# Pool-queue pacing of the token scatter into expert slots, and interleaving the second group's scatter with the return of first-group results

A Trainium2 kernel in raw Bass, reviewed for correctness before it was run.

## The reference

~~~python
import numpy as np
import jax
import jax.numpy as jnp
def _softmax(x, axis=-1):
    return jax.nn.softmax(x, axis=axis)
def _gelu(x):
    return jax.nn.gelu(x, approximate=True)
def _silu(x):
    return jax.nn.silu(x)
def _sigmoid(x):
    return jax.nn.sigmoid(x)
def _layernorm(x, axis=-1, eps=1e-05):
    m = jnp.mean(x, axis=axis, keepdims=True)
    v = jnp.var(x, axis=axis, keepdims=True)
    return (x - m) / jnp.sqrt(v + eps)
def _scatter_add(tgt, idx, src, axis=0):
    return tgt.at[idx].add(src)
def _segment_sum(src, seg, n):
    return jax.ops.segment_sum(src, seg, n)
kernel_name = 'mk_seq_postln_d1_jaxref_r8_83b021'
def setup_inputs(seed: int=0):
    np.random.seed(seed)
    _w = jnp.asarray
    def _L0_attn_setup():
        import jax, jax.numpy as jnp
        import numpy as np
        B, S, D = (4, 256, 128)
        def _xavier(key, shape):
            bound = float(np.sqrt(6.0 / (shape[0] + shape[1])))
            return jax.random.uniform(key, shape, dtype=jnp.float32, minval=-bound, maxval=bound)
        key = jax.random.key(seed)
        k0, k1, k2, k3 = jax.random.split(key, 4)
        return {'embeddings': jax.random.normal(k0, (B, S, D), dtype=jnp.float32), 'W_Q': _xavier(k1, (D, D)), 'W_K': _xavier(k2, (D, D)), 'W_V': _xavier(k3, (D, D))}
    _L0_attn_in = _L0_attn_setup()
    def _L0_ffn_setup():
        import jax, jax.numpy as jnp
        import numpy as np
        TOP_K = 2
        TEMP = 0.9
        EPS = 1e-05
        B, S, D, F, E = (2, 256, 128, 512, 8)
        def _moe_forward(x, gate_w, gate_b, w1, b1, w2, b2, ln_g, ln_b):
            logits = (x @ gate_w + gate_b) / TEMP
            topk_vals, topk_idx = jax.lax.top_k(logits, TOP_K)
            keep = jax.nn.one_hot(topk_idx, E, dtype=jnp.bool_).any(-2)
            masked = jnp.where(keep, logits, -jnp.inf)
            gate_probs = jax.nn.softmax(masked, axis=-1)
            h = jnp.einsum('bsd,edf->bsef', x, w1) + b1
            h = jax.nn.gelu(h, approximate=False)
            expert_out = jnp.einsum('bsef,efd->bsed', h, w2) + b2
            out = jnp.einsum('bse,bsed->bsd', gate_probs, expert_out)
            mu = out.mean(-1, keepdims=True)
            var = out.var(-1, keepdims=True)
            out = (out - mu) / jnp.sqrt(var + EPS) * ln_g + ln_b
            return out
        key = jax.random.key(seed)
        ks = jax.random.split(key, 4)
        scale_in = 1.0 / np.sqrt(D)
        scale_ff = 1.0 / np.sqrt(F)
        return {'x': jax.random.normal(ks[0], (B, S, D), jnp.float32), 'gate_w': jax.random.normal(ks[1], (D, E), jnp.float32) * scale_in, 'gate_b': jnp.zeros((E,), jnp.float32), 'w1': jax.random.normal(ks[2], (E, D, F), jnp.float32) * scale_in, 'b1': jnp.zeros((E, F), jnp.float32), 'w2': jax.random.normal(ks[3], (E, F, D), jnp.float32) * scale_ff, 'b2': jnp.zeros((E, D), jnp.float32), 'ln_g': jnp.ones((D,), jnp.float32), 'ln_b': jnp.zeros((D,), jnp.float32)}
    _L0_ffn_in = _L0_ffn_setup()
    _d = {'L0_attn_embeddings': _L0_attn_in['embeddings'], 'L0_attn_W_Q': _L0_attn_in['W_Q'], 'L0_attn_W_K': _L0_attn_in['W_K'], 'L0_attn_W_V': _L0_attn_in['W_V'], 'L0_ffn_gate_w': _L0_ffn_in['gate_w'], 'L0_ffn_gate_b': _L0_ffn_in['gate_b'], 'L0_ffn_w1': _L0_ffn_in['w1'], 'L0_ffn_b1': _L0_ffn_in['b1'], 'L0_ffn_w2': _L0_ffn_in['w2'], 'L0_ffn_b2': _L0_ffn_in['b2'], 'L0_ffn_ln_g': _L0_ffn_in['ln_g'], 'L0_ffn_ln_b': _L0_ffn_in['ln_b']}
    _x0 = _d['L0_attn_embeddings']
    _d['L0_attn_embeddings'] = jax.random.normal(jax.random.fold_in(jax.random.key(seed), 1), (8, 512, 128), dtype=_x0.dtype)
    del _x0
    return _d
def reference(L0_attn_embeddings, L0_attn_W_Q, L0_attn_W_K, L0_attn_W_V, L0_ffn_gate_w, L0_ffn_gate_b, L0_ffn_w1, L0_ffn_b1, L0_ffn_w2, L0_ffn_b2, L0_ffn_ln_g, L0_ffn_ln_b):
    def _L0_attn_ref(embeddings, W_Q, W_K, W_V):
        import jax, jax.numpy as jnp
        import numpy as np
        B, S, D = (4, 256, 128)
        def _xavier(key, shape):
            bound = float(np.sqrt(6.0 / (shape[0] + shape[1])))
            return jax.random.uniform(key, shape, dtype=jnp.float32, minval=-bound, maxval=bound)
        _, seq_len, d = embeddings.shape
        Q = embeddings @ W_Q
        K = embeddings @ W_K
        V = embeddings @ W_V
        scale = 1.0 / jnp.sqrt(jnp.float32(d))
        scores = jnp.einsum('bqd,bkd->bqk', Q, K) * scale
        causal = jnp.tril(jnp.ones((seq_len, seq_len), dtype=bool))
        scores = jnp.where(causal[None, :, :], scores, -jnp.inf)
        probs = jax.nn.softmax(scores, axis=-1)
        return jnp.einsum('bqk,bkd->bqd', probs, V)
    def _L0_ffn_ref(x, gate_w, gate_b, w1, b1, w2, b2, ln_g, ln_b):
        import jax, jax.numpy as jnp
        import numpy as np
        TOP_K = 2
        TEMP = 0.9
        EPS = 1e-05
        B, S, D, F, E = (2, 256, 128, 512, 8)
        def _moe_forward(x, gate_w, gate_b, w1, b1, w2, b2, ln_g, ln_b):
            logits = (x @ gate_w + gate_b) / TEMP
            topk_vals, topk_idx = jax.lax.top_k(logits, TOP_K)
            keep = jax.nn.one_hot(topk_idx, E, dtype=jnp.bool_).any(-2)
            masked = jnp.where(keep, logits, -jnp.inf)
            gate_probs = jax.nn.softmax(masked, axis=-1)
            h = jnp.einsum('bsd,edf->bsef', x, w1) + b1
            h = jax.nn.gelu(h, approximate=False)
            expert_out = jnp.einsum('bsef,efd->bsed', h, w2) + b2
            out = jnp.einsum('bse,bsed->bsd', gate_probs, expert_out)
            mu = out.mean(-1, keepdims=True)
            var = out.var(-1, keepdims=True)
            out = (out - mu) / jnp.sqrt(var + EPS) * ln_g + ln_b
            return out
        return _moe_forward(x, gate_w, gate_b, w1, b1, w2, b2, ln_g, ln_b)
    x = L0_attn_embeddings
    x = _layernorm(x + _L0_attn_ref(x, L0_attn_W_Q, L0_attn_W_K, L0_attn_W_V), axis=-1)
    x = _layernorm(x + _L0_ffn_ref(x, L0_ffn_gate_w, L0_ffn_gate_b, L0_ffn_w1, L0_ffn_b1, L0_ffn_w2, L0_ffn_b2, L0_ffn_ln_g, L0_ffn_ln_b), axis=-1)
    return x
_drawn_inputs = setup_inputs
def setup_inputs(seed=0):
    import zlib
    import numpy as np
    out = dict(_drawn_inputs(seed))
    spreads = {'L0_ffn_gate_b': (0.0, 0.1),
     'L0_ffn_b1': (0.0, 0.1),
     'L0_ffn_b2': (0.0, 0.1),
     'L0_ffn_ln_g': (1.0, 0.2),
     'L0_ffn_ln_b': (0.0, 0.1)}
    factors = {}
    for name, (base, spread) in spreads.items():
        noise = np.random.default_rng([zlib.crc32(name.encode()), seed]).standard_normal(out[name].shape)
        drawn = base * np.exp(spread * noise) if base else spread * noise
        out[name] = jnp.asarray(drawn.astype(out[name].dtype))
    for name, factor in factors.items():
        out[name] = (out[name] * factor).astype(out[name].dtype)
    return out
~~~

## The kernel before

This version passed the check below.

Parts that the change does not touch are left out, as marked.

~~~python
from contextlib import ExitStack
import concourse.bass as bass
from concourse import mybir
F32 = mybir.dt.float32
F16 = mybir.dt.float16
BF16 = mybir.dt.bfloat16
I32 = mybir.dt.int32
U32 = mybir.dt.uint32
U8 = mybir.dt.uint8
ALU = mybir.AluOpType
ACT = mybir.ActivationFunctionType
AX = mybir.AxisListType
P = 128
GROUPS = (4, 4)
UNROLL = 16
LAG = 2
TEMPERATURE = 0.9
EPS = 1e-5
WSCALE = 64.0
MASKED = -1e30
RSQRT_MAGIC = float(0x5F3759DF)
def moe_block(nc, emb, W_Q, W_K, W_V, gate_w, gate_b, w1, b1, w2, b2, ln_g, ln_b, out):
    B, S, D = emb.shape
    E, _, F = w1.shape
    TB = S // P
    NT = B * TB
    N = NT * P
    FC = F // P
    TOPK = 2
    SCALE = float(D) ** -0.5
    assert D == P and TB == 4 and sum(GROUPS) == B and E == 8 and GROUPS[0] == E // 2
    group_tiles, group_first, group_b0 = [], [], []
    for g, nb in enumerate(GROUPS):
        group_first.append(sum(group_tiles))
        group_b0.append(sum(GROUPS[:g]))
        group_tiles.append(nb * TB * TOPK + E - 1)
    J = sum(group_tiles)
    BODIES = -(-J // UNROLL)
    LAST = J - (BODIES - 1) * UNROLL
    JP = BODIES * UNROLL
    PREFILL = JP // B
    assert JP % B == 0
    SPLIT = group_first[1] // UNROLL
    ROW = D + 2
    GATE, BACK = D, D + 1
    slots = nc.dram_tensor("slots", [JP * P, ROW], F32, kind="Internal").ap()
    returned = nc.dram_tensor("returned", [TOPK * N + JP * P, D], F32, kind="Internal").ap()
    ctx = ExitStack()
    with ctx:
        def sb(name, shape, dt=F32):
            return ctx.enter_context(nc.sbuf_tensor(name, shape, dt))
        def sem(name):
            return ctx.enter_context(nc.semaphore(name))
        ident = sb("ident", [P, P])
        ident_h = sb("ident_h", [P, P], F16)
        ident_b = sb("ident_b", [P, P], BF16)
        mask = sb("mask", [P, P], BF16)
        before = sb("before", [P, P], F16)
        ones_h = sb("ones_h", [P, P], F16)
        ones = sb("ones", [P, 64])
        unused = sb("unused", [P, 1])
        expert_id = sb("expert_id", [P, E])
        wscale = sb("wscale", [P, 1])
        tile_start = sb("tile_start", [1, max(group_tiles)])
        wq, wk, wv = (sb(n, [P, D]) for n in ("wq", "wk", "wv"))
        wqkT = sb("wqkT", [P, 2 * D])
        mqk = sb("mqk", [P, D])
        x_in = sb("x_in", [P, TB, D])
        x_res = sb("x_res", [P, TB, D])
        xT = sb("xT", [P, S])
        gT = sb("gT", [P, S])
        v = sb("v", [P, TB, D])
        OFF = [P * i * (i + 1) // 2 for i in range(TB + 1)]
        probs = sb("probs", [P, OFF[TB]])
        probsT = sb("probsT", [P, OFF[TB]])
        negmax = sb("negmax", [P, NT])
        rowsum = sb("rowsum", [P, NT])
        rinv = sb("rinv", [P, TB])
        z = sb("z", [P, TB, D])
        stats = sb("stats", [P, TB, 6])
        moments = sb("moments", [P, TB, 2])
        rstd, shift = sb("rstd", [P, TB]), sb("shift", [P, TB])
        var, square = sb("var", [P, TB]), sb("square", [P, TB])
        xn = sb("xn", [P, TB, D])
        xnT = sb("xnT", [P, S])
        x1 = sb("x1", [P, NT, D])
        gw = sb("gw", [P, E])
        gb = sb("gb", [P, E])
        lng = sb("lng", [P, D])
        lnb = sb("lnb", [P, D])
        logits = sb("logits", [P, TB, E])
        top = sb("top", [P, TB, E])
        topi = sb("topi", [P, TB, E], U32)
        gap = sb("gap", [P, NT])
        egap = sb("egap", [P, NT])
        p1 = sb("p1", [P, NT])
        chosen = sb("chosen", [P, TOPK, NT, E], F16)
        NG = max(GROUPS) * TB * TOPK
        counts = sb("counts", [P, 2 * NG * E])
        running = sb("running", [P, 1 + NG, E])
        place = sb("place", [P, NG, E])
        padded_i = sb("padded_i", [P, E], I32)
        padded = sb("padded", [P, E])
        ends = sb("ends", [P, E])
        base = sb("base", [P, E])
        slot_f = sb("slot_f", [P, NG])
        slot_of = sb("slot_of", [P, len(GROUPS), NG], U32)
        HB = 4
        passed = sb("passed", [1, max(group_tiles), E])
        passed_n = sb("passed_n", [1, max(group_tiles)])
        expert_of = sb("expert_of", [1, LAG + J + 2], I32)
        rows = sb("rows", [P, TOPK, NT, ROW])
        W = 2 * F
        wf = sb("wf", [P, 2, W])
        PART = 2 * W + P
        experts = sb("experts", [P, E * PART], F16)
        BW, LO = F + D, 32
        bias_f = sb("bias_f", [LO + E, BW])
        bias_t = sb("bias_t", [LO + E, BW], F16)
        bias = sb("bias", [P, BW], F16)
        y_low = sb("y_low", [P, HB, D])
        slot_x = sb("slot_x", [P, HB, D])
        slot_meta = sb("slot_meta", [P, JP, 2])
        slot_xT = sb("slot_xT", [P, 2, 2 * P], F16)
        h = sb("h", [P, 2, F])
        hh, hl = sb("hh", [P, HB, F], F16), sb("hl", [P, HB, F], F16)
        y = sb("y", [P, JP, ROW])
        FULL = GROUPS[0] * TB // 2
        HALF, MOST = FULL // 2, FULL * 3 // 4
        assert GROUPS[1] == GROUPS[0]
        SETS = [(t0, t0 + FULL, t0 // (2 * FULL)) for t0 in range(0, NT, FULL)]
        TA = group_b0[1] * TB
        SUM_FROM = BODIES - 2
        assert TA == UNROLL
        pair = [rows[:, k, :, 0:D] for k in range(TOPK)]
        sum_stats = sb("sum_stats", [P, NT, 6])
        sum_moments = sb("sum_moments", [P, NT, 2])
        sum_var, sum_tmp = sb("sum_var", [P, NT]), sb("sum_tmp", [P, NT])
        sum_rstd, sum_shift = sb("sum_rstd", [P, NT]), sb("sum_shift", [P, NT])
        bank = [ctx.enter_context(nc.psum_tensor(f"bank{i}", [P, 512], F32)) for i in range(8)]
        A0, A1, S01, S2, S3, T0, T1, O = bank
        score = [S01[:, 0:P], S01[:, P:3 * P], S2[:, 0:3 * P], S3[:, 0:4 * P]]
        psT, psH, psY = (A0, A1), (S2, S3), (T0, T1, O, S01)
        def prefix_psum(g):
            return (A1, S01)[g][:, 0:2 * TOPK * GROUPS[g] * TB * E]
        const_ready = sem("const_ready")
        ones_ready = sem("ones_ready")
        w_loaded = sem("w_loaded")
        small_loaded = sem("small_loaded")
        x_in_loaded = sem("x_in_loaded")
        x_res_loaded = sem("x_res_loaded")
        ew_loaded = [sem(f"ew_loaded{k}") for k in range(2)]
        prefilled = sem("prefilled")
        wT_psum, wT_ready = sem("wT_psum"), sem("wT_ready")
        m_psum, m_ready = sem("m_psum"), sem("m_ready")
        xT_psum, xT_ready = sem("xT_psum"), sem("xT_ready")
        g_psum, g_ready = sem("g_psum"), sem("g_ready")
        v_psum, v_ready = sem("v_psum"), sem("v_ready")
        scores_psum, negmax_ready = sem("scores_psum"), sem("negmax_ready")
        probs_ready = sem("probs_ready")
        pT_psum, pT_ready = sem("pT_psum"), sem("pT_ready")
        attn_psum, attn_read = sem("attn_psum"), sem("attn_read")
        xn_ready, xnT_psum, xnT_ready = sem("xn_ready"), sem("xnT_psum"), sem("xnT_ready")
        rstd_ready, high_ready = sem("rstd_ready"), sem("high_ready")
        halves_ready, x1_kept = sem("halves_ready"), sem("x1_kept")
        rows_copied = [sem(f"rows_copied{g}") for g in range(len(GROUPS))]
        logits_psum, logits_read = sem("logits_psum"), sem("logits_read")
        chosen_ready = sem("chosen_ready")
        route_psum, route_read = sem("route_psum"), sem("route_read")
        egap_ready = sem("egap_ready")
        dispatch_ready, numbers_ready = sem("dispatch_ready"), sem("numbers_ready")
        dispatched = [sem(f"dispatched{g}") for g in range(len(GROUPS))]
        ws_ready = sem("ws_ready")
        wh_ready, wl_ready = sem("wh_ready"), sem("wl_ready")
        bias_loaded, bias_ready = sem("bias_loaded"), sem("bias_ready")
        slot_loaded = [sem(f"slot_loaded{s}") for s in range(HB)]
        meta_loaded = sem("meta_loaded")
        wait_held = sem("wait_held")
        slotT_psum, slotT_ready = sem("slotT_psum"), sem("slotT_ready")
        h_psum, gelu_ready, h_split = sem("h_psum"), sem("gelu_ready"), sem("h_split")
        y_psum, y_low_ready, y_ready = sem("y_psum"), sem("y_low_ready"), sem("y_ready")
        y_returned = [sem(f"y_returned{g}") for g in range(len(GROUPS))]
        pair_loaded = [sem(f"pair_loaded{i}") for i in range(len(SETS))]
        moments_ready = [sem(f"moments_ready{i}") for i in range(len(SETS))]
        normed = [sem(f"normed{i}") for i in range(len(SETS))]
        x1_ready, scaled, added = sem("x1_ready"), sem("scaled"), sem("added")
        summed = [sem(f"summed{i}") for i in range(len(SETS))]
        res_ready, stored = [sem(f"res_ready{i}") for i in range(len(SETS))], sem("stored")
        rest_ready = sem("rest_ready")
        pairs_added = sem("pairs_added")
        NCONST, FIRST_CONST = 14, 7
        UNITS = 3
        UNIT = [(0, 1), (2,), (3,)]
        block = ctx.enter_context(nc.Block())
        emb_t = emb.rearrange("b (t p) d -> b p t d", p=P)
        def halves_of(b):
            return rows[:].bitcast(F16)[:, 0, bass.ds(b * TB, TB), :]
        def load_pair(engine, i, t0, t1):
            for k in range(TOPK):
                engine.dma_start(pair[k][:, t0:t1, :],
                                 returned[k * N + t0 * P:k * N + t1 * P, :].rearrange("(t p) d -> p t d", p=P)).then_inc(pair_loaded[i], 16)
        def wf_chunks(k):
            return wf[:, k, :].rearrange("p (c d) -> p c d", d=P)
        def chunks(e, low):
            return experts[:, bass.ds(e * PART, 2 * W)].rearrange("p (c k d) -> p c k d", k=2, d=P)[:, :, low, :]
        @block.sync
        def _(sp):
            def batch(x, b):
                return x[b] if isinstance(b, int) else x[bass.ds(b, 1)].rearrange("a p t d -> (a p) t d")
            def prefill(b):
                sp.dma_start(slots[bass.ds(b * (PREFILL * P), PREFILL * P), :].rearrange("(j p) w -> p j w", p=P),
                             y[:, bass.ds(b * PREFILL, PREFILL), :]).then_inc(prefilled, 16)
            def keep_x1(b):
                sp.wait_ge(xn_ready, b + 1)
                sp.dma_start(x1[:, bass.ds(b * TB, TB), :], xn[:]).then_inc(x1_kept, 16)
            def copy_rows(b, group):
                tiles = bass.ds(b * TB, TB)
                sp.wait_ge(halves_ready, b + 1)
                sp.dma_start(rows[:, 1, tiles, 0:D], rows[:, 0, tiles, 0:D]).then_inc(rows_copied[group], 16)
            def load_x_in(b):
                sp.wait_ge(xT_psum, b)
                sp.dma_start(x_in[:], batch(emb_t, b)).then_inc(x_in_loaded, 16)
            def load_x_res(b):
                sp.wait_ge(attn_read, b)
                sp.dma_start(x_res[:], batch(emb_t, b)).then_inc(x_res_loaded, 16)
            def load_experts(pair):
                for k in range(2):
                    e = 2 * pair + k
                    if not isinstance(e, int) or e >= 2:
                        sp.wait_ge(wl_ready, e - 1)
                    sp.dma_start(wf[:, k, 0:F], w1[bass.ds(e, 1)].rearrange("a p f -> (a p) f")).then_inc(ew_loaded[k], 16)
                    sp.dma_start(wf[:, k, F:W].rearrange("p (c d) -> p c d", c=FC),
                                 w2[bass.ds(e, 1)].rearrange("a (c p) d -> p (a c) d", p=P)).then_inc(ew_loaded[k], 16)
            def beside_step(b, group, experts=False):
                load_x_in(b + 2)
                if experts:
                    load_experts(b)
                keep_x1(b - 1)
                prefill(b)
                load_x_res(b + 1)
                copy_rows(b - 1, group)
            sp.dma_start(x_in[:], emb_t[0]).then_inc(x_in_loaded, 16)
            sp.dma_start(wq[:], W_Q).then_inc(w_loaded, 16)
            sp.dma_start(wk[:], W_K).then_inc(w_loaded, 16)
            sp.dma_start(wv[:], W_V).then_inc(w_loaded, 16)
            sp.dma_start(x_res[:], emb_t[0]).then_inc(x_res_loaded, 16)
            load_experts(0)
            sp.dma_start(gw[:], gate_w).then_inc(small_loaded, 16)
            for row, src, n in ((gb, gate_b, E), (lng, ln_g, D), (lnb, ln_b, D)):
                sp.dma_start(row[:], src.rearrange("(a e) -> a e", a=1).broadcast_to([P, n])).then_inc(small_loaded, 16)
            for r in (0, LO):
                sp.dma_start(bias_f[r:r + E, 0:F], b1).then_inc(bias_loaded, 16)
                sp.dma_start(bias_f[r:r + E, F:BW], b2).then_inc(bias_loaded, 16)
            load_x_in(1)
            load_x_in(2)
            load_x_res(1)
            sp.wait_ge(const_ready, NCONST)
            prefill(0)
            with sp.Fori(1, E // 2) as b:
                beside_step(b, 0, experts=True)
            for b in range(E // 2, GROUPS[0] + 1):
                beside_step(b, 0)
            for b in range(GROUPS[0] + 1, B - 2):
                beside_step(b, 1)
            keep_x1(B - 3)
# ... lines 266 to 271 left out
            keep_x1(B - 1)
            for g in range(len(GROUPS)):
                sp.wait_ge(dispatched[g], 16 * TOPK * GROUPS[g] * TB)
                i0, i1 = ((0, SPLIT), (SPLIT, BODIES))[g]
                def load_meta(i):
# ... lines 277 to 320 left out
        def _(pe):
# ... lines 322 to 407 left out
            def prefix_sums(g):
                pe.wait_ge(chosen_ready, group_b0[g] + GROUPS[g])
                t0, n = group_b0[g] * TB, GROUPS[g] * TB
                picked = chosen[:, :, t0:t0 + n, :].rearrange("p k t e -> p k (t e)")
                for k, weights in enumerate((before, ones_h)):
# ... lines 413 to 427 left out
            ROUTE_AT = group_b0[1] + 1
# ... lines 429 to 510 left out
        def _(act):
# ... lines 512 to 569 left out
            def gate_exp(g):
                t0, n = group_b0[g] * TB, GROUPS[g] * TB
                act.wait_ge(chosen_ready, group_b0[g] + GROUPS[g])
                nc.scalar.activation(egap[:, t0:t0 + n], gap[:, t0:t0 + n], ACT.Exp,
                                     scale=1.0 / TEMPERATURE).then_inc(egap_ready, 1)
# ... lines 575 to 585 left out
            ROUTE_AT = group_b0[1] + 1
# ... lines 587 to 642 left out
        def _(dve):
# ... lines 644 to 738 left out
            ROUTE_LINKS = 14
            def assign_link(g, q):
                v = nc.vector
                t0, n, nt, j0 = group_b0[g] * TB, GROUPS[g] * TB, group_tiles[g], LAG + group_first[g]
                m, w = TOPK * n, TOPK * n * E
                by_row = "p (a e) -> p a e"
# ... lines 745 to 768 left out
                        v.tensor_tensor(place_k, place_k, chosen[:, k, t0:t0 + n, :], ALU.mult)
                    dve.wait_ge(egap_ready, g + 1)
                    v.tensor_scalar(gate_p, q_, WSCALE, WSCALE, ALU.mult, ALU.add)
                elif q == 9:
                    v.reciprocal(gate_p, gate_p)
                    v.tensor_reduce(slot_f[:, 0:m], place_, AX.X, ALU.add)
                elif q == 10:
                    v.tensor_copy(rows[:, 0, t0:t0 + n, GATE], gate_p)
                    v.tensor_tensor(rows[:, 1, t0:t0 + n, GATE], gate_p, q_, ALU.mult)
                    v.tensor_scalar(slot_of[:, g, 0:m], slot_f[:, 0:m], float(group_first[g] * P), None,
                                    ALU.add).then_inc(dispatch_ready, 1)
                elif q == 11:
                    v.tensor_tensor(passed[:, 0:nt, :],
                                    tile_start[:, 0:nt].rearrange("p (t a) -> p t a", a=1).broadcast_to([1, nt, E]),
                                    ends[0:1, :].rearrange(by_row, a=1).broadcast_to([1, nt, E]), ALU.is_ge)
                elif q == 12:
                    v.tensor_reduce(passed_n[:, 0:nt], passed[:, 0:nt, :], AX.X, ALU.add)
                else:
                    v.tensor_scalar(expert_of[:, j0:j0 + nt], passed_n[:, 0:nt], float(E - 1), None, ALU.min).then_inc(numbers_ready, 1)
            nc.vector.memset(running[:, 0, :], 0.0)
            nc.vector.memset(ones[:], 1.0).then_inc(ones_ready, 1)
            dve.wait_ge(ones_ready, 1)
            maxima(0)
            ROUTE_AT = group_b0[1] + 1
            dve.wait_ge(small_loaded, 64)
            dve.wait_ge(const_ready, NCONST)
            split_biases()
            step(0, first=True)
            with dve.Fori(1, ROUTE_AT) as b:
                step(b)
            for q in range(ROUTE_LINKS):
                assign_link(0, q)
                dve.drain()
            with dve.Fori(ROUTE_AT, B - 1) as b:
                step(b)
            step(B - 1, last=True)
            low_halves(B - 1)
            norm_and_choose(B, norm=False)
            assign_link(1, 0)
            dve.drain()
            def split(i, s, sums=(), before=(), chain=None, route=None):
                dve.wait_ge(gelu_ready, i * UNROLL + (s + 1))
                nc.vector.tensor_copy(hh[:, s % HB, :], h[:, s % 2, :])
                if chain is not None and chain < LINKS:
                    moments_link(chain, 0, TA)
                if route is not None:
                    assign_link(1, route)
                dve.drain()
                nc.vector.tensor_tensor(hl[:, s % HB, :], h[:, s % 2, :], hh[:, s % HB, :], ALU.subtract).then_inc(h_split, 1)
                for t in before:
                    nc.vector.bn_aggr(sum_moments[:, t, :], sum_stats[:, t, :])
                for t in sums:
                    dve.wait_ge(pairs_added, t // 2 + 1)
                    nc.vector.bn_stats(sum_stats[:, t, :], pair[0][:, t, :])
            def weigh(j, s):
                tile = bass.ds(j, 1)
                flat = "p a d -> p (a d)"
                dve.wait_ge(y_low_ready, j + 1)
                nc.vector.scalar_tensor_tensor(out=y[:, tile, 0:D].rearrange(flat), in0=psY[s % HB][:, 0:D],
                                               scalar=slot_meta[:, tile, 0:1].rearrange(flat), in1=y_low[:, s % HB, :],
                                               op0=ALU.mult, op1=ALU.add).then_inc(y_ready, 1)
            def tiles_of(s):
                done = max(s - LAG, 0) + max(s - UNROLL + LAG, 0)
                return range(done, done + (s >= LAG) + (s >= UNROLL - LAG))
            def body(i, first=False, last=False, sums=False):
                dve.wait_ge(meta_loaded, (i + 1) * 16)
                for s in range(LAST if last else UNROLL):
                    if sums:
                        split(i, s, tiles_of(s), tiles_of(s - 1))
                    elif last:
                        split(i, s, before=tiles_of(UNROLL - 1) if s == 0 else (), chain=s if s > 1 else None)
                    else:
                        split(i, s, route=2 * s + 1 if first and 2 * s + 1 < ROUTE_LINKS else None)
                    if not first or s >= LAG:
                        weigh(i * UNROLL + (s - LAG), (s - LAG) % UNROLL)
                    if first and 2 * s + 2 < ROUTE_LINKS:
                        assign_link(1, 2 * s + 2)
                        dve.drain()
            LINKS = 12
            def moments_link(q, t0, t1):
                rstd_, var_, tmp_ = sum_rstd[:, t0:t1], sum_var[:, t0:t1], sum_tmp[:, t0:t1]
                one = "p (t a) -> p t a"
                if q < 2:
                    half = (t0 + t1) // 2
                    for t in (range(t0, half), range(half, t1))[q]:
                        nc.vector.bn_aggr(sum_moments[:, t, :], sum_stats[:, t, :])
                elif q == 2:
                    nc.vector.tensor_scalar(var_.rearrange(one, a=1), sum_moments[:, t0:t1, 1:2], EPS, None, ALU.add)
                elif q < LINKS - 1:
                    rsqrt_step(q - 3, rstd_, var_, tmp_)
                else:
                    for i, (u0, u1, g) in enumerate(SETS):
                        if t0 <= u0 and u1 <= t1:
                            nc.vector.scalar_tensor_tensor(out=sum_shift[:, u0:u1].rearrange(one, a=1), in0=sum_moments[:, u0:u1, 0:1],
                                                           scalar=-1.0, in1=sum_rstd[:, u0:u1].rearrange(one, a=1),
                                                           op0=ALU.mult, op1=ALU.mult).then_inc(moments_ready[i], 1)
            body(0, first=True)
            with dve.Fori(1, SUM_FROM) as i:
                body(i)
            body(SUM_FROM, sums=True)
            body(BODIES - 1, last=True)
            for s in range(LAG):
                weigh(J - LAG + s, (J - LAG + s) % UNROLL)
            def moments_of(t0, t1):
                for t in range(t0, t1):
                    nc.vector.bn_stats(sum_stats[:, t, :], pair[0][:, t, :])
                for q in range(LINKS):
                    if q != 1:
                        dve.drain()
                    moments_link(q, t0, t1)
            def normalise(i, second, first, end):
                t0 = SETS[i][0]
                for t in range(t0 + first, t0 + end):
                    m = nc.vector.tensor_scalar(pair[second][:, t, :], pair[0][:, t, :], sum_moments[:, t, 0:1],
                                                sum_rstd[:, t:t + 1], ALU.subtract, ALU.mult)
                return m
            def times_ln_g(i, first, end):
                t0 = SETS[i][0]
                z_ = pair[0][:, t0 + first:t0 + end, :]
                nc.vector.tensor_tensor(z_, z_, lng[:].rearrange("p (a d) -> p a d", a=1).broadcast_to([P, end - first, D]), ALU.mult)
            def plus_residual(i, first, end):
                t0 = SETS[i][0]
                z_ = pair[0][:, t0 + first:t0 + end, :]
                nc.vector.tensor_tensor(z_, z_, x1[:, t0 + first:t0 + end, :], ALU.add)
            first_, a1, b0, b1 = SETS
            normalise(0, 0, MOST, FULL)
            dve.drain()
            dve.wait_ge(normed[0], 3)
            dve.wait_ge(x1_ready, 1)
            times_ln_g(0, 0, FULL)
            dve.drain()
            plus_residual(0, 0, FULL)
            dve.drain()
            moments_of(first_[0], first_[1])
            dve.wait_ge(pair_loaded[2], 16 * TOPK)
            nc.vector.tensor_tensor(pair[0][:, b0[0]:b0[1], :], pair[0][:, b0[0]:b0[1], :], pair[1][:, b0[0]:b0[1], :], ALU.add)
            dve.drain()
            dve.wait_ge(summed[1], 1)
            moments_of(a1[0], b0[1])
            dve.wait_ge(added, 1)
            moments_of(b1[0], b1[1])
            dve.drain()
            normalise(3, 0, HALF, FULL)
            dve.drain()
            times_ln_g(3, HALF, FULL)
            dve.wait_ge(normed[3], 1)
            times_ln_g(3, 0, HALF)
            dve.drain()
            plus_residual(3, 0, FULL)
            dve.drain()
            dve.wait_ge(summed[2], 1)
            moments_of(b0[0], b1[1])
            dve.drain()
            normalise(3, 1, 0, HALF).then_inc(res_ready[3], 1)
            normalise(3, 1, HALF, FULL).then_inc(res_ready[3], 1)
            normalise(2, 1, MOST, FULL).then_inc(rest_ready, 1)
        @block.gpsimd
        def _(pool):
            made = sem("made")
            g = nc.gpsimd
            g.memset(ident[:], 0.0).then_inc(made, 1)
            g.memset(wscale[:], WSCALE).then_inc(const_ready, 1)
            g.memset(mask[:], 0.0).then_inc(made, 1)
            g.memset(before[:], 1.0).then_inc(made, 1)
            g.memset(ones_h[:], 1.0).then_inc(const_ready, 1)
            pool.wait_ge(made, 3)
            g.affine_select(out=ident[:], in_=ident[:], compare_op=ALU.not_equal, fill=1.0, base=0,
                            pattern=[[-1, P]], channel_multiplier=1).then_inc(const_ready, 1)
            g.affine_select(out=mask[:], in_=mask[:], compare_op=ALU.is_ge, fill=MASKED, base=0,
                            pattern=[[-1, P]], channel_multiplier=1).then_inc(const_ready, 1)
            g.affine_select(out=before[:], in_=before[:], compare_op=ALU.is_gt, fill=0.0, base=0,
                            pattern=[[1, P]], channel_multiplier=-1).then_inc(const_ready, 1)
            pool.wait_ge(const_ready, 5)
            g.tensor_copy(ident_h[:], ident[:]).then_inc(const_ready, 1)
            g.tensor_copy(ident_b[:], ident[:]).then_inc(const_ready, 1)
            g.iota(expert_id[:], [[1, E]], base=0, channel_multiplier=0, allow_small_or_imprecise_dtypes=True).then_inc(const_ready, 1)
            g.iota(tile_start[:], [[P, max(group_tiles)]], base=0, channel_multiplier=0,
                   allow_small_or_imprecise_dtypes=True).then_inc(const_ready, 1)
            g.iota(rows[:, :, :, BACK].bitcast(I32), [[N, TOPK], [P, NT]], base=0, channel_multiplier=1).then_inc(const_ready, 1)
            g.memset(y[:], 0.0).then_inc(made, 1)
            pool.wait_ge(made, 4)
            g.iota(y[:, :, BACK].bitcast(I32), [[P, JP]], base=TOPK * N, channel_multiplier=1).then_inc(const_ready, 1)
            g.memset(expert_of[:], 0).then_inc(const_ready, 1)
            g.memset(bias[:], 0.0).then_inc(const_ready, 1)
            by_expert = experts[:].rearrange("p (e m) -> p e m", e=E)[:, :, 2 * W:PART]
            g.memset(by_expert, 0.0).then_inc(made, 1)
            pool.wait_ge(made, 5)
            g.affine_select(out=by_expert, in_=by_expert, compare_op=ALU.not_equal, fill=1.0, base=0,
                            pattern=[[-1, E], [0, P]], channel_multiplier=1).then_inc(made, 1)
            pool.wait_ge(made, 6)
            g.affine_select(out=by_expert, in_=by_expert, compare_op=ALU.not_equal, fill=1.0, base=-LO,
                            pattern=[[-1, E], [0, P]], channel_multiplier=1).then_inc(const_ready, 1)
            def split_experts(pair):
                for k in range(2):
                    pool.wait_ge(ew_loaded[k], pair * 32 + 32)
                    g.tensor_tensor(wf[:, k, :], wf[:, k, :], wscale[:].broadcast_to([P, W]), ALU.mult).then_inc(ws_ready, 1)
                for k in range(2):
                    e = 2 * pair + k
                    pool.wait_ge(wh_ready, e + 1)
                    g.tensor_tensor(chunks(e, 1), wf_chunks(k), chunks(e, 0), ALU.subtract).then_inc(wl_ready, 1)
            def dispatch(gr, t0, t1):
                n = GROUPS[gr] * TB
                for t in range(t0, t1):
                    for k in range(TOPK):
                        c = k * n + t
                        g.indirect_dma_start(slots, bass.IndirectOffsetOnAxis(ap=slot_of[:, gr, c:c + 1], axis=0),
                                             rows[:, k, group_b0[gr] * TB + t, :], None).then_inc(dispatched[gr], 16)
            with pool.Fori(0, E // 2) as p:
                split_experts(p)
            pool.wait_ge(dispatch_ready, 1)
            pool.wait_ge(prefilled, 16 * -(-group_tiles[0] // PREFILL))
            pool.wait_ge(rows_copied[0], 16 * GROUPS[0])
            dispatch(0, 0, GROUPS[0] * TB)
            def give_back(j0, j1, gr):
                for j in range(j0, j1):
                    pool.wait_ge(y_ready, j + 1)
                    g.indirect_dma_start(returned, bass.IndirectOffsetOnAxis(ap=slot_meta[:, j, 1:2].bitcast(U32), axis=0),
                                         y[:, j, 0:D], None).then_inc(y_returned[gr], 16)
            pool.wait_ge(x1_kept, 16 * B)
            for b in range(B):
                x1_b = x1[:, b * TB:(b + 1) * TB, :]
                ins = g.tensor_tensor(x1_b, x1_b, lnb[:].rearrange("p (a d) -> p a d", a=1).broadcast_to([P, TB, D]), ALU.add)
            ins.then_inc(x1_ready, 1)
            EARLY = 2
            give_back(0, EARLY, 0)
            pool.wait_ge(dispatch_ready, 2)
            pool.wait_ge(prefilled, 16 * B)
            pool.wait_ge(rows_copied[1], 16 * GROUPS[1])
            dispatch(1, 0, GROUPS[1] * TB)
            give_back(EARLY, group_first[1], 0)
            sums_at = SUM_FROM * UNROLL - 1
            give_back(group_first[1], sums_at, 1)
            for u in range(TA // 2):
                give_back(sums_at + u, sums_at + u + 1, 1)
                for n in range(2):
                    if 2 * u == SETS[n][0]:
                        pool.wait_ge(pair_loaded[n], 16 * TOPK)
                two = slice(2 * u, 2 * u + 2)
                g.tensor_tensor(pair[0][:, two, :], pair[0][:, two, :], pair[1][:, two, :], ALU.add).then_inc(pairs_added, 1)
            give_back(sums_at + TA // 2, J, 1)
            for n, i in enumerate((1, 2)):
                t0, t1, _ = SETS[i]
                z_ = pair[0][:, t0:t1, :]
                pool.wait_ge(normed[i], 1)
                g.tensor_tensor(z_, z_, lng[:].rearrange("p (a d) -> p a d", a=1).broadcast_to([P, t1 - t0, D]),
                                ALU.mult).then_inc(scaled, 1)
                pool.wait_ge(scaled, n + 1)
                g.tensor_tensor(z_, z_, x1[:, t0:t1, :], ALU.add).then_inc(summed[i], 1)
                if n == 0:
                    t0, t1, _ = SETS[3]
                    pool.wait_ge(pair_loaded[3], 16 * TOPK)
                    g.tensor_tensor(pair[0][:, t0:t1, :], pair[0][:, t0:t1, :], pair[1][:, t0:t1, :], ALU.add).then_inc(added, 1)
_INS = ["L0_attn_embeddings", "L0_attn_W_Q", "L0_attn_W_K", "L0_attn_W_V", "L0_ffn_gate_w", "L0_ffn_gate_b",
        "L0_ffn_w1", "L0_ffn_b1", "L0_ffn_w2", "L0_ffn_b2", "L0_ffn_ln_g", "L0_ffn_ln_b"]
def kernel(**inputs):
    import numpy as _np
    import concourse.bacc as _bacc
    from concourse import mybir as _mybir
    from concourse.bass_utils import run_bass_kernel_spmd as _run
    nc = _bacc.Bacc("TRN2", target_bir_lowering=False, num_devices=1)
    arrays, args = {}, []
    for name in _INS:
        a = _np.ascontiguousarray(inputs[name])
        arrays[f"in_{name}_dram"] = a
        args.append(nc.dram_tensor(f"in_{name}_dram", a.shape, _mybir.dt.from_np(a.dtype), kind="ExternalInput").ap())
    shape = arrays["in_L0_attn_embeddings_dram"].shape
    args.append(nc.dram_tensor("out_0_dram", shape, _mybir.dt.float32, kind="ExternalOutput").ap())
    moe_block(nc, *args)
    r = _run(nc, [arrays], core_ids=[0])
    return r.results[0]["out_0_dram"]
~~~

## The change

The Pool queue issues two kinds of indirect DMA: `dispatch`, which scatters token rows into expert slots, and `give_back`, which returns finished expert rows. The change spaces the dispatch DMAs by running a short `memset` of `PAUSE` elements into a scratch row before each one. It also alternates one second-group token tile with one first-group `give_back`, so that first-group results no longer queue behind all 32 second-group scatters. The arithmetic, the slot assignment and every semaphore total stay as they were.

~~~diff
--- before.py
+++ after.py
@@ -17,8 +17,9 @@
 TEMPERATURE = 0.9
 EPS = 1e-5
 WSCALE = 64.0
 MASKED = -1e30
+PAUSE = 480
 RSQRT_MAGIC = float(0x5F3759DF)
 def moe_block(nc, emb, W_Q, W_K, W_V, gate_w, gate_b, w1, b1, w2, b2, ln_g, ln_b, out):
     B, S, D = emb.shape
     E, _, F = w1.shape
@@ -58,8 +59,9 @@
         before = sb("before", [P, P], F16)
         ones_h = sb("ones_h", [P, P], F16)
         ones = sb("ones", [P, 64])
         unused = sb("unused", [P, 1])
+        pause_out = sb("pause_out", [1, PAUSE])
         expert_id = sb("expert_id", [P, E])
         wscale = sb("wscale", [P, 1])
         tile_start = sb("tile_start", [1, max(group_tiles)])
         wq, wk, wv = (sb(n, [P, D]) for n in ("wq", "wk", "wv"))
@@ -965,13 +967,16 @@
                 for k in range(2):
                     e = 2 * pair + k
                     pool.wait_ge(wh_ready, e + 1)
                     g.tensor_tensor(chunks(e, 1), wf_chunks(k), chunks(e, 0), ALU.subtract).then_inc(wl_ready, 1)
+            def pause():
+                g.memset(pause_out[:], 0.0)
             def dispatch(gr, t0, t1):
                 n = GROUPS[gr] * TB
                 for t in range(t0, t1):
                     for k in range(TOPK):
                         c = k * n + t
+                        pause()
                         g.indirect_dma_start(slots, bass.IndirectOffsetOnAxis(ap=slot_of[:, gr, c:c + 1], axis=0),
                                              rows[:, k, group_b0[gr] * TB + t, :], None).then_inc(dispatched[gr], 16)
             with pool.Fori(0, E // 2) as p:
                 split_experts(p)
@@ -993,10 +998,12 @@
             give_back(0, EARLY, 0)
             pool.wait_ge(dispatch_ready, 2)
             pool.wait_ge(prefilled, 16 * B)
             pool.wait_ge(rows_copied[1], 16 * GROUPS[1])
-            dispatch(1, 0, GROUPS[1] * TB)
-            give_back(EARLY, group_first[1], 0)
+            for t in range(GROUPS[1] * TB):
+                dispatch(1, t, t + 1)
+                give_back(EARLY + t, EARLY + t + 1, 0)
+            give_back(EARLY + GROUPS[1] * TB, group_first[1], 0)
             sums_at = SUM_FROM * UNROLL - 1
             give_back(group_first[1], sums_at, 1)
             for u in range(TA // 2):
                 give_back(sums_at + u, sums_at + u + 1, 1)
~~~

## The check

The check is the build for the chip, then a run in the instruction-level simulator with its race detector on. The run must end, and the outputs must be finite and agree with the reference within bounds. The ways it can end:

A. it passes
B. a data race: two accesses to the same memory (SBUF, PSUM or DRAM) that nothing orders, a PSUM bank conflict among them
C. a semaphore race: a wait that different increments can meet, or an increment or clear that is not ordered with a wait and can change what the wait sees
D. deadlock or hang: instructions wait on each other for ever, whether the build finds the cycle, the simulator stops, or the run times out
E. NaN or inf turns up in an output or on the way
F. wrong values: finite, but they differ from the reference by more than the check allows
G. a read of memory that was never written or still holds another tile's data, or an access out of bounds
H. the build refuses the kernel: no space, an operand or instruction that the hardware rules do not allow, or a check of the builder such as low-precision accumulation
I. the chip stops the program with an error

## The review, before the run

**Return coverage.** `GROUPS[1] * TB` is 16 and `EARLY` is 2. The loop returns tiles 2 to 17, and the tail `give_back(EARLY + GROUPS[1] * TB, group_first[1], 0)` returns 18 to 38. With `give_back(0, EARLY, 0)` that is 39 tiles, each once and in the old order. `y_returned[0]` still ends at 16·39.

**Dispatch counts.** `dispatch(1, t, t + 1)` over t = 0..15 issues 32 DMAs. `dispatched[1]` reaches 512, which is what `16 * TOPK * GROUPS[g] * TB` asks for. The column `c = k * n + t` still uses n = 16, so no slot column changes.

**Deadlock.** Second-group dispatch now waits on first-group compute. The last dispatch, t = 15, follows `give_back(16)`, which needs `y_ready >= 17`. With J = 78 and UNROLL = 16, `SPLIT` is 2, so bodies 0 and 1 (tiles 0..31) are loaded on `dispatched[0]` alone.
- `weigh(16)` comes in body 1 at s = 2, before body 2 needs any second-group slot.
- `dispatch_ready` 2 comes from link 10 in body 0, and links do not wait on Pool there.
- `pairs_added` is first needed in body 3.

No cycle appears in the code shown.

**DRAM.** `slots` rows of group 1 start at 39·128. First-group loads in bodies 0 and 1 stop at tile 31. The prefill wait `16 * B` and the `rows_copied[1]` wait still stand before the second dispatch. `returned` rows are written in the same order as before. Overwriting `rows` through `load_pair` stays downstream of the dispatches that read it.

**`y` against prefill.** `weigh` on tiles 0..29 touches prefill blocks 0..2, which the first dispatch already waited for.

**Space.** The SBUF tensors add up to about 200.6 KB per partition. `pause_out` adds 1,920 B, which stays below the roughly 208 KiB usable that the Trainium skill's SBUF page gives.

**Reads and values.** Nothing reads `pause_out`, so it can bring in neither NaN nor a wrong number. Its shape `[1, 480]` is legal for a Pool memset.

**The scratch row itself.** `g.memset(pause_out[:], 0.0)` runs 64 times on the same 480 words. It carries no `then_inc`, and no wait follows it. In `dispatch(0, ...)` 32 of these run with only asynchronous `indirect_dma_start` calls between them. Those DMAs increment `dispatched[0]`, which Pool never waits on. In the second group the `y_ready` waits stand between pairs of pauses, but within a tile the two memsets for k = 0 and k = 1 have no wait at all.

So each pair of neighbouring memsets is a write after write on one engine, ordered by program order only. The Trainium skill's GPSIMD page says consecutive Pool instructions are no barrier between the Q7 cores. A one-partition row belongs to one core, so the silicon would probably order these writes and the bytes are equal anyway. A detector that works by completion does not look at values.

The rest of the kernel shows what discipline it was written to. `g.memset(y[:], 0.0).then_inc(made, 1)` is followed by `pool.wait_ge(made, 4)` before `g.iota(y[:, :, BACK]...)`, which only writes `y`. That is the same write-after-write pattern on the same engine, and it is guarded. `pool.wait_ge(scaled, n + 1)` guards a same-partition dependency on Pool in the latency-critical tail. The pause has no such guard.

The doubt is whether the detector accepts in-order writes of one engine. Nothing visible in the passing version leaves such a pair unguarded, so nothing shows that it does.

**Least trust:** the repeated unsignalled write to `pause_out`. A completion increment with a wait before the next memset would close it, or a separate row for each pause if there were space for 64 of them.

Chances: A 40, B 50, C 2, D 4, E 0.5, F 1, G 1, H 1, I 0.5.

Forecast: B

## The result

The version failed with a data race.

~~~text
RaceCondition: Single-core race (core 0)
WRITE(pause_out) without proper synchronization with prior op WRITE(pause_out) which is Pool instruction #42, but this WRITE is only synchronized with Pool instructions through #39.
Prior Instruction I-7017 :  PL Memset wait:S[rows_copied0]>=64 out=[dt.float32@pause_out_set:[[480, 1], [1, 480]]] mode=Const constant=0 
Current Instruction I-7021 :  PL Memset out=[dt.float32@pause_out_set:[[480, 1], [1, 480]]] mode=Const constant=0 
~~~

## The repair

A later version passed the same check. Against the failing version:

~~~diff
--- before.py
+++ after.py
@@ -921,18 +921,19 @@
             dve.wait_ge(summed[2], 1)
             moments_of(b0[0], b1[1])
             dve.drain()
             normalise(3, 1, 0, HALF).then_inc(res_ready[3], 1)
             normalise(3, 1, HALF, FULL).then_inc(res_ready[3], 1)
             normalise(2, 1, MOST, FULL).then_inc(rest_ready, 1)
         @block.gpsimd
         def _(pool):
             made = sem("made")
+            paused = sem("paused")
             g = nc.gpsimd
             g.memset(ident[:], 0.0).then_inc(made, 1)
             g.memset(wscale[:], WSCALE).then_inc(const_ready, 1)
             g.memset(mask[:], 0.0).then_inc(made, 1)
             g.memset(before[:], 1.0).then_inc(made, 1)
             g.memset(ones_h[:], 1.0).then_inc(const_ready, 1)
             pool.wait_ge(made, 3)
             g.affine_select(out=ident[:], in_=ident[:], compare_op=ALU.not_equal, fill=1.0, base=0,
                             pattern=[[-1, P]], channel_multiplier=1).then_inc(const_ready, 1)
@@ -963,25 +964,26 @@
             def split_experts(pair):
                 for k in range(2):
                     pool.wait_ge(ew_loaded[k], pair * 32 + 32)
                     g.tensor_tensor(wf[:, k, :], wf[:, k, :], wscale[:].broadcast_to([P, W]), ALU.mult).then_inc(ws_ready, 1)
                 for k in range(2):
                     e = 2 * pair + k
                     pool.wait_ge(wh_ready, e + 1)
                     g.tensor_tensor(chunks(e, 1), wf_chunks(k), chunks(e, 0), ALU.subtract).then_inc(wl_ready, 1)
             def pause():
-                g.memset(pause_out[:], 0.0)
+                g.memset(pause_out[:], 0.0).then_inc(paused, 1)
             def dispatch(gr, t0, t1):
                 n = GROUPS[gr] * TB
                 for t in range(t0, t1):
                     for k in range(TOPK):
                         c = k * n + t
                         pause()
+                        pool.wait_ge(paused, (gr * GROUPS[0] * TB + t) * TOPK + k + 1)
                         g.indirect_dma_start(slots, bass.IndirectOffsetOnAxis(ap=slot_of[:, gr, c:c + 1], axis=0),
                                              rows[:, k, group_b0[gr] * TB + t, :], None).then_inc(dispatched[gr], 16)
             with pool.Fori(0, E // 2) as p:
                 split_experts(p)
             pool.wait_ge(dispatch_ready, 1)
             pool.wait_ge(prefilled, 16 * -(-group_tiles[0] // PREFILL))
             pool.wait_ge(rows_copied[0], 16 * GROUPS[0])
             dispatch(0, 0, GROUPS[0] * TB)
             def give_back(j0, j1, gr):
~~~

## Which parts matter

Each of these was run through the same check:

- only the part of the repair at lines 930 to 930 (from `g = nc.gpsimd`) of the failing version: failed with a data race, as before
- the repair without its part at lines 972 to 972 (from `g.memset(pause_out[:], 0.0)`) of the failing version: deadlocked ("DeadlockException: Deadlock detected! / simulate(): machine quiescent with 14 timeline(s) still parked — deadlock: /   core 0 I-194: parked on SemWait { wait: SyncWait { sync_type: semaphore, id: 143, ant_name: Some("dispatched0"), wait_mode: sem_ge_imm, wait_value: Some(512), wait_reg: None }, receive_overhead_ns: 0 }")
- the repair without its part at lines 979 to 979 (from `g.indirect_dma_start(slots, bass.IndirectOffsetOnAxis(ap=slot_of[:, gr`) of the failing version: failed with a data race, as before

## Why

**The fault.** `pause()` is `g.memset(pause_out[:], 0.0)`. It carries no `then_inc`, and nothing waits for it. `dispatch` calls it before every scatter, so 16·2 = 32 memsets per group, 64 in all, write the same 480 words.

**How the message comes about.** `pool.wait_ge(rows_copied[0], 16 * GROUPS[0])` asks for 64, and `dispatch(0, 0, GROUPS[0] * TB)` follows it. The first instruction there is the pause for t = 0, k = 0.

The tool prints the prior write with `wait:S[rows_copied0]>=64`, so the prior write is that pause. The next write to `pause_out` in code order is the pause for k = 1 of the same t. Between the two stands only `indirect_dma_start`, whose increment goes to `dispatched[0]`. No printed Pool line waits on that semaphore. The current instruction, a memset with no wait printed, fits that second pause.

The prior write is Pool instruction #42. The later one counts as synchronized "only ... through #39". Program order on one engine, from #42 to the later write, did not count as order for the detector here. That both memsets write zeros does not matter to it either.

**What the repair does.** It adds three things:
- `paused = sem("paused")`;
- `.then_inc(paused, 1)` on the memset;
- `pool.wait_ge(paused, (gr * GROUPS[0] * TB + t) * TOPK + k + 1)` before the scatter.

With `GROUPS[0] * TB` = 16, the waited values run 1 to 32 in group 0 and 33 to 64 in group 1. Each value equals the number of pauses issued so far. Pool therefore passes the wait only after the newest memset has completed, and the next memset comes later in Pool's order. This orders every neighbouring pair, across the two groups as well. It is real ordering, not a silenced check.

**What the runs of parts decide.**
- The semaphore alone still races.
- The increment without the wait still races, so a signal nobody waits on gives no order.
- The wait without the increment deadlocks. In Pool's order the first `wait_ge(paused, 1)` stands before the first scatter, and nothing raises `paused`. In the sync block, `sp.wait_ge(dispatched[g], 16 * TOPK * GROUPS[g] * TB)` for g = 0 asks for 512, the value at which the tool shows I-194 parked. That count needs the scatters Pool never reaches.

In this repair the increment and the wait are needed together, and the declaration supplies the semaphore that both use.

**What is unrelated.** The repaired version keeps the interleaving of `dispatch(1, t, t + 1)` with `give_back`, and it passes. The interleaving plays no part in this failure, and the reported pair lies in group 0, before that loop.

**What is not settled.** The evidence does not show how the tool numbers Pool instructions, or which event gave the order through #39. It also does not show whether the unsignalled memset really delayed the scatter it preceded.

## On a chip

Harm on a chip is unlikely: both memsets write the same zeros to one partition, and no printed line reads `pause_out`. The Trainium skill's GPSIMD page says consecutive Pool instructions are no barrier between the cores. It also says a core serves its own 16 partitions and starts its next share after finishing the last, so a one-partition row stays on one core. No hardware run is shown.

## The review in hindsight

The forecast was right, and so was the place it trusted least. The step that decided it was comparing the new line with the kernel's own habits. `g.memset(y[:], 0.0).then_inc(made, 1)` with `pool.wait_ge(made, 4)` guards a write-after-write on the same engine, and `pause()` has no such guard. The review also found the right place: in `dispatch(0, ...)` the memsets run with only `indirect_dma_start` calls between them. The remedy it named, "A completion increment with a wait before the next memset", is what the repair does, with the wait placed before the scatter. Its other remedy, "a separate row for each pause", is not run.

One small flaw remains. It left 40 for A although, by its own account, nothing in the passing version showed the detector accepting program order on one engine. Its "about 200.6 KB per partition" agrees with the printed allocations, though the review does not show the sum.

## What to carry to other kernels

When a change adds a delay or dummy instruction on an engine other than TensorE that writes a scratch buffer, treat that buffer like any other: list its writes and, between each two, look for a wait that depends on the completion of the earlier one, or, where one engine makes both, for an explicit drain of that engine; a wait on something else that happens to stand there does not order them. In this check, program order on the Pool queue did not order two memsets of the same bytes, although nothing read them and the values were equal. The order took a completion increment and a wait on it together: the increment alone still raced, and the wait alone deadlocked.
